# A change to a kernel

A Trainium2 kernel in raw Bass. Each change is traced through the code before it is run; then its result is given, and at the end why.

## The inputs

From the reference program:

~~~python
kernel_name = 'mk_sandwich_d1_jaxref_r4_687e42'
~~~

The reference program's inputs, by name, type and shape:

~~~text
L0_attn_x: float32 [8, 512, 256]
L0_attn_W_in: float32 [1088, 256]
L0_attn_dw_weight: float32 [512, 4]
L0_attn_dw_bias: float32 [512]
L0_attn_W_bc: float32 [4096, 512]
L0_attn_W_out: float32 [256, 512]
L0_attn_skip: float32 [512]
L0_attn_A_log: float32 [32, 32]
L0_attn_dt_bias: float32 [32]
L0_ffn_W1: float32 [1024, 256]
L0_ffn_b1: float32 [1024]
L0_ffn_W2: float32 [256, 1024]
L0_ffn_b2: float32 [256]
~~~

## The kernel

This version passes the check below. Parts that the changes do not touch are left out, as marked.

~~~python
from contextlib import ExitStack
import concourse.bass as bass
from concourse import mybir
F32 = mybir.dt.float32
ALU = mybir.AluOpType
ACT = mybir.ActivationFunctionType
AX = mybir.AxisListType
P = 128
B, T, D = 8, 512, 256
TT = T // P
KD = D // P
DI = 512
KI = DI // P
H, N, DH = 32, 32, 16
HP = P // N
HG = H // HP
NJ = 4
# ... lines 18 to 24 stand in the diff
EXP_CAP = 2e4
TINY = 1e-12
class Signal:
    def __init__(self, ctx, nc, name, per, step=1, credited=True):
        self.sem, self.per, self.step = ctx.enter_context(nc.semaphore(name)), per, step
        self.given = per if credited else 0
    def at(self, b, item):
        return (b * self.per + self.given + item + 1) * self.step
class Own:
    def __init__(self, sem):
        self.sem, self.n = sem, 0
    def one(self):
        self.n += 1
        return 1
# ... lines 39 to 42 left out
def project(nc, a, dram):
    with ExitStack() as ctx:
        def sb(name, shape):
            return ctx.enter_context(nc.sbuf_tensor(name, shape, F32))
        def sem(name):
            return ctx.enter_context(nc.semaphore(name))
        ident = sb("p_ident", [P, P])
# ... lines 50 to 62 left out
        conv = sb("conv", [P, KI, T])
        val = sb("val", [P, KI, T])
        gate = sb("gate", [P, KI, T])
# ... lines 66 to 76 stand in the diff
        ps_w = [ctx.enter_context(nc.psum_tensor(f"ps_w{k}", [P, T], F32)) for k in range(BANKS)]
        ps_l = ctx.enter_context(nc.psum_tensor("ps_l", [P, T], F32))
# ... lines 79 to 84 stand in the diff
        xn_ready = sig("xn_ready", TT)
        var_ready = sig("var_ready", 1)
        sd_ready = sig("sd_ready", 1)
# ... lines 88 to 109 left out
        with nc.Block() as block:
            @block.sync
            def _(sp):
                for dst, src in ((ident, a["ident"]), (taps, a["taps"]), (dw_bias, a["dw_bias"]),
                                 (skip, a["skip"]), (dt_bias, a["dt_bias"])):
                    sp.dma_start(dst.ap(), src).then_inc(consts_in, 16)
                sp.dma_start(w_in.ap(), a["w_inT"].rearrange("(k p) o -> p k o", p=P)).then_inc(consts_in, 16)
                for s in (compact_in, steps_stored, val_stored, gate_stored, svg_stored, u_stored):
                    sp.sem_inc(s.sem, s.given * s.step)
                with sp.Fori(0, B) as b:
                    sp.wait_ge(logit_ready.sem, logit_ready.at(b, 0))
                    for n in range(2):
                        sp.dma_start(compact[:, n, :], logits[n * H:(n + 1) * H, :].rearrange("h (c t) -> h c t", c=TT)
                                     ).then_inc(compact_in.sem, compact_in.step)
                    sp.wait_ge(gate_ready.sem, gate_ready.at(b, KI - 1))
                    sp.dma_start(dram["gateT"][b], gate.ap()).then_inc(gate_stored.sem, gate_stored.step)
                    sp.wait_ge(val_ready.sem, val_ready.at(b, KI - 1))
                    sp.dma_start(dram["valT"][b], val.ap()).then_inc(val_stored.sem, val_stored.step)
                    sp.wait_ge(steps_ready.sem, steps_ready.at(b, 0))
                    for name, src in (("n_alpha", n_alpha.ap()), ("beta", beta.ap()), ("dt", dt.ap()),
# ... lines 130 to 136 stand in the diff
                    sp.wait_ge(u_ready.sem, u_ready.at(b, TT - 1))
                    sp.dma_start(dram["u"][b], u.ap()).then_inc(u_stored.sem, u_stored.step)
                for s in (steps_stored, val_stored, gate_stored, svg_stored, u_stored):
                    sp.wait_ge(s.sem, s.at(B - 1, s.per - 1))
            @block.gpsimd
            def _(pool):
                with pool.Fori(0, B) as b:
# ... lines 144 to 146 left out
            def _(pe):
                for s in (xT_made, logit_made, tile_made, u_made):
                    pe.sem_inc(s.sem, s.given * s.step)
                pe.wait_ge(consts_in, 96)
                def transpose_xn(b):
                    pe.wait_ge(xn_ready.sem, xn_ready.at(b, TT - 1))
                    pe.wait_ge(xnT_ready.sem, xnT_ready.at(b, -1))
                    for k in range(KD):
                        for t in range(TT):
                            mm = pe.transpose(ps_x[k][:, t * P:(t + 1) * P], xn[:, t, k * P:(k + 1) * P], ident.ap())
                    mm.then_inc(xT_made.sem, xT_made.step)
                def tile(b, i):
# ... lines 159 to 164 left out
                    col = (DI + i * P) if i < KI else (i - KI) * P
                    for k in range(KD):
                        mm = pe.matmul(ps_w[i % BANKS].ap(), w_in[:, k, col:col + P], xnT[:, k, :],
                                       start=(k == 0), stop=(k == KD - 1))
                    mm.then_inc(tile_made.sem, tile_made.step)
                def body(b, last):
                    pe.wait_ge(xnT_ready.sem, xnT_ready.at(b, KD - 1))
                    pe.wait_ge(logit_ready.sem, logit_ready.at(b, -1))
                    for k in range(KD):
                        mm = pe.matmul(ps_l[0:2 * H, :], w_in[:, k, 2 * DI:2 * DI + 2 * H], xnT[:, k, :],
# ... lines 175 to 181 left out
                    for t in range(TT):
                        pe.wait_ge(val_ready.sem, val_ready.at(b, KI - 1))
                        pe.wait_ge(u_ready.sem, u_ready.at(b, t - 2))
                        for k in range(KI):
                            mm = pe.transpose(ps_u[t % 2][:, k * P:(k + 1) * P], val[:, k, t * P:(t + 1) * P], ident.ap())
# ... lines 187 to 239 left out
            def _(dve):
# ... lines 241 to 285 left out
                def step_sizes(b):
                    dve.wait_ge(one_ez_ready.sem, one_ez_ready.at(b, 0))
                    dve.wait_ge(steps_stored.sem, steps_stored.at(b, -1))
                    dve.tensor_scalar(kd.ap(), w.ap(), 1.0, TINY, ALU.subtract, ALU.max).then_inc(own.sem, own.one())
                    dve.wait_ge(own.sem, own.n)
                    dve.reciprocal(dt.ap(), kd.ap()).then_inc(own.sem, own.one())
                    dve.wait_ge(own.sem, own.n)
                    dve.tensor_tensor(dt.ap(), dt.ap(), ez.ap(), ALU.mult).then_inc(own.sem, own.one())
                    dve.wait_ge(exps_ready.sem, exps_ready.at(b, 2))
                    dve.tensor_scalar(kd.ap(), ek.ap(), 1.0, 1.0 / K_MAX, ALU.add, ALU.mult).then_inc(own.sem, own.one())
                    dve.wait_ge(own.sem, own.n)
                    dve.tensor_tensor(dt.ap(), dt.ap(), lz.ap(), ALU.mult).then_inc(own.sem, own.one())
                    dve.reciprocal(kd.ap(), kd.ap()).then_inc(own.sem, own.one())
                    dve.wait_ge(own.sem, own.n)
                    dve.tensor_scalar(dt.ap(), dt.ap(), DT_MIN, DT_MAX, ALU.max, ALU.min).then_inc(own.sem, own.one())
                    dve.wait_ge(own.sem, own.n)
                    dve.tensor_tensor(kd.ap(), kd.ap(), dt.ap(), ALU.mult).then_inc(own.sem, own.one())
# ... lines 303 to 315 stand in the diff
                    if not last:
                        layernorm(b + 1)
                    dve.wait_ge(val_ready.sem, val_ready.at(b, -1))
# ... lines 319 to 324 left out
                    for i in range(KI):
                        dve.wait_ge(val_ready.sem, val_ready.at(b, i))
                        dve.scalar_tensor_tensor(out=svg[:, i, :], in0=val[:, i, :], scalar=skip[:, i:i + 1],
                                                 in1=gate[:, i, :], op0=ALU.mult, op1=ALU.mult).then_inc(svg_ready.sem, svg_ready.step)
# ... lines 329 to 335 left out
                over_rows(dve, body)
def mix(nc, a, dram):
# ... lines 338 to 346 stand in the diff
        def ps(name):
            return ctx.enter_context(nc.psum_tensor("m_ps_" + name, [P, T], F32))
        def sem(name):
            return ctx.enter_context(nc.semaphore("m_" + name))
        def sig(name, per, step=1, credited=True):
            return Signal(ctx, nc, "m_" + name, per, step, credited)
# ... lines 353 to 367 stand in the diff
        raw = [sb(f"raw{s}", [P, NJ, T]) for s in range(2)]
        sq = sb("sq", [P, 2, T])
        scale = sb("scale", [P, NJ, T])
        rows_ = sb("rows", [P, T])
        compact = sb("compact", [P, SEG])
        factor = sb("factor", [P, SEG])
        k = [sb(f"k{s}", [P, 2, T]) for s in range(2)]
# ... lines 375 to 395 stand in the diff
        val_in = sig("val_in", 1, 16)
        u_in = [sig(f"u_in{s}", HG // 2, 16) for s in range(2)]
# ... lines 398 to 407 left out
        a_made = sig("a_made", HG * NJ)
        raw_ready = sig("raw_ready", HG * NJ)
        sq_ready = sig("sq_ready", HG * NJ)
        sums_made = sig("sums_made", HG * NJ)
# ... lines 412 to 415 left out
        scale_in = sig("scale_in", HG * HP, 16)
        scaled = sig("scaled", HG)
# ... lines 418 to 449 stand in the diff
                def heads(name, b, h, groups):
                    return dram[name][b].rearrange("(g h) t -> h g t", h=HP)[h, groups]
                def load_u(b, group):
                    heads_of_group = slice(group * HP * DH, (group + 1) * HP * DH)
                    sp.dma_start(u[:, group % 2], dram["u"][b][:, :, heads_of_group]
                                 ).then_inc(u_in[group % 2].sem, u_in[group % 2].step)
                def load_n_alpha(b, half):
                    groups = slice(half * HALF, (half + 1) * HALF)
                    for h in range(HP):
                        sp.dma_start(shear[h * N:(h + 1) * N, 1, groups, :],
                                     spread(heads("n_alpha", b, h, groups))).then_inc(n_alpha_in[half].sem, n_alpha_in[half].step)
                def load_beta(b, group):
                    for h in range(HP):
                        sp.dma_start(shear[h * N:(h + 1) * N, 0, group, :],
                                                           spread(dram["beta"][b, group * HP + h])).then_inc(beta_in[group].sem, beta_in[group].step)
                def load_e_end(b):
                    for h in range(HP):
                        sp.dma_start(e_end[h * N:(h + 1) * N, 0, :, :], spread(heads("e_end", b, h, slice(0, HG)))).then_inc(e_end_in.sem, e_end_in.step)
# ... lines 468 to 471 left out
                                     spread(dram["gd"][b, group * HP + h])).then_inc(d.sem, d.step)
# ... lines 473 to 508 left out
                def body(b, last):
                    for group in range(HG):
# ... lines 511 to 515 left out
                        if not last:
                            if group % HALF == 0:
                                sp.wait_ge(stepped.sem, stepped.at(b, group // HALF))
                                load_n_alpha(b + 1, group // HALF)
                            if group == LAST - 1:
                                sp.wait_ge(a_made.sem, a_made.at(b, HG * NJ - 1))
                                sp.dma_start(valT.ap(), dram["valT"][b + 1]).then_inc(val_in.sem, val_in.step)
                            load_beta(b + 1, group)
                        if not (last and group >= LAST - 1):
                            sp.wait_ge(coef_ready.sem, coef_ready.at(b, group))
                            load_gd(*((b, group + 2) if group < LAST - 1 else (b + 1, group + 2 - HG)))
                        if ahead:
                            sp.wait_ge(y_made.sem, y_made.at(b, group - 1))
# ... lines 529 to 531 left out
                    if not last:
                        load_e_end(b + 1)
                over_rows(sp, body)
            @block.tensor
            def _(pe):
                for s in (a_made, sums_made, g_made, kT_made, dX_made, y_made):
                    pe.sem_inc(s.sem, s.given * s.step)
                pe.wait_ge(consts_in, 80)
                pe.wait_ge(const_set, 5)
                def products(b, group, js):
                    for j in js:
# ... lines 543 to 546 left out
                        for kt in range(KI):
                            mm = pe.matmul(ps_a[j % 2].ap(), w_bc[:, j, kt, :], valT[:, kt, :],
                                           start=(kt == 0), stop=(kt == KI - 1))
                        mm.then_inc(a_made.sem, a_made.step)
                        if j:
                            sum_squares(b, group, j - 1)
                def sum_squares(b, group, j):
                    pe.wait_ge(sq_ready.sem, sq_ready.at(b, group * NJ + j))
# ... lines 555 to 607 stand in the diff
                                heads = slice(h * N, (h + 1) * N)
# ... lines 609 to 615 stand in the diff
                inner(0, 0, True)
                def body(b, last):
                    for group in range(HG):
                        more = not (last and group >= LAST - 1)
# ... lines 620 to 624 left out
                        if not (last and group == LAST):
# ... lines 626 to 628 left out
            def _(act):
# ... lines 630 to 643 left out
                def evacuate(b, group, j, loads=True):
# ... lines 645 to 647 left out
                    act.wait_ge(a_made.sem, a_made.at(b, group * NJ + j))
                    act.wait_ge(sums_made.sem, sums_made.at(b, group * NJ + j - 2))
                    act.activation(sq[:, j % 2, :], ps_a[j % 2].ap(), ACT.Square).then_inc(sq_ready.sem, sq_ready.step)
                    act.activation(raw[s][:, j, :], ps_a[j % 2].ap(), ACT.Copy).then_inc(raw_ready.sem, raw_ready.step)
# ... lines 652 to 654 left out
                def norms(b, group):
                    act.wait_ge(sums_made.sem, sums_made.at(b, group * NJ + NJ - 1))
                    act.wait_ge(compact_in.sem, compact_in.at(b, group * NJ - 1))
                    act.activation(rows_.ap(), ps_s.ap(), ACT.Sqrt).then_inc(norm_ready.sem, norm_ready.step)
                def copy_kT(b, group):
# ... lines 660 to 666 stand in the diff
                    act.activation(y.ap(), ps_y.ap(), ACT.Copy).then_inc(y_ready.sem, y_ready.step)
                    act.wait_ge(y_ready.sem, y_ready.at(b, group))
                    for h in range(HP):
                        act.dma_start(dram["yT"][b, group, h * DH:(h + 1) * DH, :],
                                      y[h * N:h * N + DH, :]).then_inc(y_stored.sem, y_stored.step)
# ... lines 672 to 721 left out
            def _(dve):
                for s in (stepped, sum_ready, rows_ready, scaled, raw_used, k_ready, q_ready, g_ready, dX_ready,
                          coef_ready, X_ready):
                    dve.sem_inc(s.sem, s.given * s.step)
                dve.memset(one.ap(), 1.0).then_inc(const_set, 1)
                dve.memset(e_end.ap(), 1.0).then_inc(const_set, 1)
                dve.memset(factor.ap(), 1.0).then_inc(const_set, 1)
                dve.memset(ps_y.ap(), 0.0).then_inc(const_set, 1)
                dve.memset(carry.ap(), 1.0).then_inc(const_set, 1)
                own = Own(own_dve)
                dve.wait_ge(const_set, 5)
                dve.memset(carry[:, :, 0:1], 0.0).then_inc(own.sem, own.one())
                for row in range(2):
                    for comp in range(2):
                        dve.memset(psi[:, row, comp, :, :, 0:1], 1.0 if row == comp else 0.0).then_inc(own.sem, own.one())
                dve.wait_ge(own.sem, own.n)
# ... lines 738 to 746 stand in the diff
                    dve.wait_ge(beta_scaled.sem, beta_scaled.at(b, half * HALF + HALF - 1))
                    dve.wait_ge(stepped.sem, stepped.at(b, half - 1))
                    dve.wait_ge(raw_used.sem, raw_used.at(b - 1, half * HALF + HALF - 1))
                    dve.wait_ge(coef_ready.sem, coef_ready.at(b - 1, half * HALF + HALF - 1))
                def step_psi(b, half, first, last):
                    for i in range(first, last):
                        t = i // 2
                        if i:
# ... lines 755 to 761 stand in the diff
                                                    prod[:, :, ::-1, :], ALU.add)
                            ins.then_inc(steps.sem, steps.one()) if t < C - 1 else ins.then_inc(stepped.sem, stepped.step)
                def step_rows(b, half, t):
                    before = steps.n
                    for row in range(2):
                        if t:
                            dve.wait_ge(steps.sem, before if row else before - 1)
                        dve.tensor_tensor(prod[:, row], psi_t[half][:, row, :, :, t], shear_t[half][:, :, :, t],
                                          ALU.mult).then_inc(steps.sem, steps.one())
                    for row in range(2):
                        dve.wait_ge(steps.sem, before + 1 + row)
                        ins = dve.tensor_tensor(psi_t[half][:, row, :, :, t + 1], psi_t[half][:, row, :, :, t],
                                                prod[:, row, ::-1, :], ALU.add)
                        ins.then_inc(steps.sem, steps.one()) if row == 0 or t < C - 1 else ins.then_inc(stepped.sem, stepped.step)
# ... lines 776 to 786 left out
                def scales(b, group, between):
                    dve.wait_ge(compact_in.sem, compact_in.at(b, (group + 1) * NJ - 1))
                    dve.tensor_scalar(compact.ap(), compact.ap(), NORM_EPS, None, ALU.add).then_inc(own.sem, own.one())
                    between(1)
                    dve.wait_ge(own.sem, own.n)
                    dve.reciprocal(compact.ap(), compact.ap()).then_inc(own.sem, own.one())
                    between(1)
                    dve.wait_ge(factor_in.sem, factor_in.at(b, 3 * (group + 1) - 1))
                    dve.wait_ge(own.sem, own.n)
                    dve.tensor_tensor(compact.ap(), compact.ap(), factor.ap(), ALU.mult).then_inc(rows_ready.sem, rows_ready.step)
                    between(1)
                start_psi(0, 0)
                for t in range(C):
                    if t == C // 2:
                        scales(0, 0, lambda n: None)
                    step_rows(0, 0, t)
                log_sum(0, 0)
                clear_counts()
                def body(b, last):
                    dve.wait_ge(e_end_in.sem, e_end_in.at(b, HP - 1))
                    for group in range(HG):
# ... lines 808 to 814 stand in the diff
                            nonlocal done
                            n = min(n, end_at - done)
                            if n and done == 0:
# ... lines 818 to 834 stand in the diff
                        b_scaled = own.n
                        advance(1)
                        dve.wait_ge(raw_ready.sem, raw_ready.at(b, group * NJ + 3))
                        dve.tensor_tensor(r4[:, 2:4, :], r4[:, 2:4, :], scale[:, 2:4, :], ALU.mult).then_inc(scaled.sem, scaled.step)
# ... lines 839 to 845 stand in the diff
                        kz_made = own.n
                        advance(1)
                        dve.tensor_tensor(by_chunk(kt), over_rows_of(r4[:, 1, :]),
                                          psi[:, :, 1, group, :, 1:], ALU.mult).then_inc(own.sem, own.one())
                        kx_made = own.n
                        advance(1)
                        dve.wait_ge(scaled.sem, scaled.at(b, group))
                        dve.wait_ge(det_ready.sem, det_ready.at(b, group))
                        dve.tensor_tensor(r4[:, 2:4, :], r4[:, 2:4, :],
                                          det[s].ap().unsqueeze(1).to_broadcast([P, 2, T]), ALU.mult).then_inc(own.sem, own.one())
                        c_scaled = own.n
                        advance(1)
                        dve.wait_ge(own.sem, kx_made)
                        dve.tensor_tensor(k[s].ap(), k[s].ap(), kt.ap(), ALU.add).then_inc(k_ready.sem, k_ready.step)
                        advance(1)
                        dve.wait_ge(own.sem, c_scaled)
                        dve.wait_ge(k_ready.sem, k_ready.at(b, group))
                        dve.tensor_tensor(by_chunk(kt), over_rows_of(r4[:, 2, :]),
                                          psi[:, :, 1, group, :, 1:], ALU.mult).then_inc(own.sem, own.one())
                        advance(1)
                        dve.tensor_tensor(by_chunk(q[s])[:, ::-1], over_rows_of(r4[:, 3, :]),
                                          psi[:, :, 0, group, :, 1:], ALU.mult).then_inc(raw_used.sem, raw_used.step)
                        cz_made = own.n
                        advance(1)
                        dve.wait_ge(own.sem, cz_made)
                        dve.wait_ge(raw_used.sem, raw_used.at(b, group))
                        dve.tensor_tensor(q[s][:, 0, :], kt[:, 1, :], q[s][:, 0, :], ALU.subtract).then_inc(own.sem, own.one())
                        advance(1)
# ... lines 874 to 910 stand in the diff
                                advance(1)
                                dve.wait_ge(own.sem, v_made)
                            into = V.ap() if c else dX[:, 0]
                            dve.tensor_tensor(cross.ap(), coef[:, :, :, c].unsqueeze(3).to_broadcast([P, 2, 2, DH]),
                                              into.unsqueeze(1).to_broadcast([P, 2, 2, DH]), ALU.mult).then_inc(own.sem, own.one())
                            cross_made = own.n
                            advance(1)
                            dve.wait_ge(own.sem, cross_made)
# ... lines 919 to 928 stand in the diff
    F32R = mybir.dt.float32r
    with ExitStack() as ctx:
        def sb(name, shape, dt=F32):
            return ctx.enter_context(nc.sbuf_tensor("f_" + name, shape, dt))
        def sem(name):
            return ctx.enter_context(nc.semaphore("f_" + name))
        def sig(name, per, step=1, credited=True):
            return Signal(ctx, nc, "f_" + name, per, step, credited)
        ident = sb("ident", [P, P])
# ... lines 938 to 949 left out
        half = sb("half", [P, 2])
# ... lines 951 to 961 left out
        on = sb("on", [P, TT, D])
# ... lines 963 to 970 left out
        ps_o = [ctx.enter_context(nc.psum_tensor(f"f_ps_o{k}", [P, 2, D], F32)) for k in range(2)]
        ps_x = [ctx.enter_context(nc.psum_tensor(f"f_ps_x{k}", [P, T], F32)) for k in range(KD)]
        ps_h = [ctx.enter_context(nc.psum_tensor(f"f_ps_h{k}", [P, T], F32)) for k in range(2)]
        ps_2 = [ctx.enter_context(nc.psum_tensor(f"f_ps_2{k}", [P, 2, D], F32)) for k in range(2)]
        consts_in = sem("consts_in")
        weights_in = sem("weights_in")
        const_set = sem("const_set")
        sums_made = sem("sums_made")
# ... lines 979 to 995 left out
        g_ready = sig("g_ready", KF)
# ... lines 997 to 1011 left out
        with nc.Block() as block:
# ... lines 1013 to 1057 left out
            def _(pe):
# ... lines 1059 to 1061 left out
                def project_out(b, s, t):
# ... lines 1063 to 1065 left out
                    for k in range(KI):
                        mm = pe.matmul(ps_o[t // 2][:, t % 2, :], y[s][:, k, t * P:(t + 1) * P], w_out[:, k, :],
# ... lines 1068 to 1070 left out
                def transpose_xn(b):
                    pe.wait_ge(xn_ready.sem, xn_ready.at(b, 0))
                    pe.wait_ge(xl_ready.sem, xl_ready.at(b, -1))
                    for k in range(KD):
                        for t in range(TT):
                            mm = pe.transpose(ps_x[k][:, t * P:(t + 1) * P], xn[:, t, k * P:(k + 1) * P], ident.ap())
# ... lines 1077 to 1086 left out
                def body(b, s, i, left):
                    pe.wait_ge(xl_ready.sem, xl_ready.at(b, KD - 1))
                    for f in range(KF):
                        pe.wait_ge(g_ready.sem, g_ready.at(b, f - 2))
                        for k in range(KD):
                            for part in (xh, xl):
                                mm = pe.matmul(ps_h[f % 2].ap(), t1[:, k, f * P:(f + 1) * P], part[:, k, :],
# ... lines 1094 to 1102 left out
                    for t in range(TT):
                        for f in range(KF):
                            for part in (gh, gl):
                                mm = pe.matmul(ps_2[t // 2][:, t % 2, :], part[:, f, t * P:(t + 1) * P], t2[:, f, :],
                                               start=(f == 0 and part is gh), stop=(f == KF - 1 and part is gl),
                                               skip_group_check=True)
# ... lines 1109 to 1162 left out
            def _(dve):
# ... lines 1164 to 1232 left out
                def body(b, s, i, left):
# ... lines 1234 to 1254 left out
                    dve.reciprocal(rstd[2].ap(), sd[2].ap()).then_inc(own.sem, own.one())
# ... lines 1256 to 1259 left out
                    dve.tensor_tensor(res.ap(), x1[s].ap(), o2.ap(), ALU.add).then_inc(res_ready.sem, res_ready.step)
# ... lines 1261 to 1263 left out
                rows(dve, body)
def build(nc, a, out):
    def scratch(name, *shape):
# ... lines 1267 to 1273 stand in the diff
    }
    project(nc, a, dram)
    mix(nc, a, dram)
    ffn(nc, a, dram, out)
_OUTS = [((B, T, D), "float32")]
def kernel(L0_attn_x, L0_attn_W_in, L0_attn_dw_weight, L0_attn_dw_bias, L0_attn_W_bc, L0_attn_W_out, L0_attn_skip,
# ... lines 1280 to 1287 left out
    steps = w_in[2 * DI:].reshape(H, 2, D)
# ... lines 1289 to 1313 left out
~~~

## The check

Each version is built for the chip and then run in the instruction-level simulator with its race detector on. The run must end, and the outputs must be finite and agree with the reference within bounds. A version can fail by a data race, a semaphore race, a deadlock, NaN or inf, wrong values, a read of memory that it has not written, or a refusal by the build. The simulator fills memory that was never written with NaN and refuses most reads of bytes that still belong to an earlier tile.

## Change 1, to the kernel above

~~~diff
--- before.py
+++ after.py
@@ -18,7 +18,9 @@
 TAPS = 4
 FF = 1024
 KF = FF // P
-C = P
+C = 64
+NC = T // C
+PAIRS = NC // 2
 LN_EPS = 1e-5
 NORM_EPS = 1e-8
 DT_MIN, DT_MAX, K_MAX = 1e-4, 0.1, 0.5
@@ -66,11 +68,12 @@
         svg = sb("svg", [P, KI, T])
         u = sb("p_u", [P, TT, DI])
         logits = sb("logits", [2 * H, T])
-        compact = sb("p_compact", [P, 2, C])
+        compact = sb("p_compact", [P, 2, P])
         ez, ek, lz, w, dt, kd, zero, e_inv, n_alpha, beta = (
-            sb(name, [P, C]) for name in ("ez", "ek", "lz", "w", "dt", "kd", "zero", "e_inv", "n_alpha", "beta"))
-        gd = sb("gd", [P, C])
-        E = sb("E", [P, C + 1])
+            sb(name, [P, P]) for name in ("ez", "ek", "lz", "w", "dt", "kd", "zero", "e_inv", "n_alpha", "beta"))
+        gd = sb("gd", [P, P])
+        E = sb("E", [P, 2, C + 1])
+        e_last = sb("e_last", [P, 2])
         eps = sb("p_eps", [P, 1])
         ps_x = [ctx.enter_context(nc.psum_tensor(f"ps_x{k}", [P, T], F32)) for k in range(KD)]
         BANKS = 3
@@ -79,6 +82,8 @@
         ps_u = [ctx.enter_context(nc.psum_tensor(f"ps_u{k}", [P, T], F32)) for k in range(2)]
         def sig(name, per, step=1, credited=True):
             return Signal(ctx, nc, "p_" + name, per, step, credited)
+        def halves(v):
+            return v.ap().rearrange("p (c t) -> p c t", c=2)
         consts_in = sem("p_consts_in")
         const_set = sem("p_const_set")
         x_in = sig("x_in", 1, 16, credited=False)
@@ -130,7 +135,7 @@
                                       ("e_inv", e_inv.ap()), ("gd", gd.ap())):
                         sp.dma_start(dram[name][b].rearrange("h (c t) -> (h c) t", c=TT), src
                                      ).then_inc(steps_stored.sem, steps_stored.step)
-                    sp.dma_start(dram["e_end"][b].rearrange("h (c o) -> (h c) o", o=1), e_inv[:, C - 1:C]
+                    sp.dma_start(dram["e_end"][b].rearrange("h (c o) -> (h c) o", o=2), e_last.ap()
                                  ).then_inc(steps_stored.sem, steps_stored.step)
                     sp.wait_ge(svg_ready.sem, svg_ready.at(b, KI - 1))
                     sp.dma_start(dram["svgT"][b], svg.ap()).then_inc(svg_stored.sem, svg_stored.step)
@@ -303,13 +308,16 @@
                     dve.wait_ge(own.sem, own.n)
                     dve.tensor_scalar(kd.ap(), kd.ap(), 1.0, None, ALU.add).then_inc(own.sem, own.one())
                     dve.wait_ge(own.sem, own.n)
-                    dve.tensor_tensor_scan(E[:, 1:], kd.ap(), zero.ap(), 1.0, ALU.mult, ALU.add).then_inc(own.sem, own.one())
-                    dve.wait_ge(own.sem, own.n)
-                    dve.reciprocal(e_inv.ap(), E[:, 1:]).then_inc(own.sem, own.one())
-                    dve.tensor_tensor(beta.ap(), dt.ap(), E[:, 0:C], ALU.mult).then_inc(own.sem, own.one())
+                    for c in range(2):
+                        dve.tensor_tensor_scan(E[:, c, 1:], halves(kd)[:, c, :], halves(zero)[:, c, :], 1.0,
+                                               ALU.mult, ALU.add).then_inc(own.sem, own.one())
+                    dve.wait_ge(own.sem, own.n)
+                    dve.reciprocal(halves(e_inv), E[:, :, 1:]).then_inc(own.sem, own.one())
+                    dve.tensor_tensor(halves(beta), halves(dt), E[:, :, 0:C], ALU.mult).then_inc(own.sem, own.one())
                     dve.wait_ge(own.sem, own.n)
                     dve.scalar_tensor_tensor(out=n_alpha.ap(), in0=dt.ap(), scalar=-1.0, in1=e_inv.ap(),
                                              op0=ALU.mult, op1=ALU.mult).then_inc(own.sem, own.one())
+                    dve.tensor_copy(e_last.ap(), halves(e_inv)[:, :, C - 1]).then_inc(own.sem, own.one())
                     dve.wait_ge(own.sem, own.n)
                     dve.tensor_tensor(gd.ap(), n_alpha.ap(), beta.ap(), ALU.mult).then_inc(steps_ready.sem, steps_ready.step)
                 def body(b, last):
@@ -338,9 +346,7 @@
     LAST = HG - 1
     HALF = HG // 2
     SEG = NJ * HP * T // P
-    STEPS = (33, 33, 33, 29)
-    MID_STEPS, LATE_STEPS = 18, 6
-    assert sum(STEPS) == C
+    STEPS = C // HALF
     with ExitStack() as ctx:
         def sb(name, shape):
             return ctx.enter_context(nc.sbuf_tensor("m_" + name, shape, F32))
@@ -353,15 +359,14 @@
         ident = sb("ident", [P, P])
         head_sum = sb("head_sum", [P, N])
         causal = sb("causal", [P, C])
-        head_block = sb("head_block", [P, HP, DH])
-        carry = sb("carry", [P, TT, C])
+        carry = sb("carry", [P, NC, C])
         A = sb("A", [P, HG])
         nA = sb("nA", [P, HG])
         one = sb("one", [P, 1])
-        psi = sb("psi", [P, 2, 2, HG, TT, C + 1])
+        psi = sb("psi", [P, 2, 2, HG, NC, C + 1])
         shear = sb("shear", [P, 2, HG, T])
-        prod = sb("prod", [P, 2, 2, HALF * TT])
-        e_end = sb("e_end", [P, 2, HG, TT])
+        prod = sb("prod", [P, 2, 2, HALF * NC])
+        e_end = sb("e_end", [P, 2, HG, NC])
         w_bc = sb("w_bc", [P, NJ, KI, P])
         valT = sb("valT", [P, KI, T])
         u = sb("u", [P, 2, TT, HP * DH])
@@ -375,21 +380,20 @@
         q = [sb(f"q{s}", [P, 2, T]) for s in range(2)]
         det = [sb(f"det{s}", [P, T]) for s in range(2)]
         kt = sb("kt", [P, 2, T])
-        g = sb("g", [P, HP, T])
-        kT = sb("kT", [P, 2, (TT - 1) * P])
-        dX = sb("dX", [P, TT - 1, 2, DH])
-        X = sb("X", [P, TT - 1, 2, DH])
+        g = sb("g", [P, HP, PAIRS * C])
+        kT = sb("kT", [P, 2, T])
+        dX = sb("dX", [P, NC - 1, 2, DH])
+        X = sb("X", [P, NC - 1, 2, DH])
         cross = sb("cross", [P, 2, 2, DH])
         V = sb("V", [P, 2, DH])
-        end = sb("end", [P, 2, TT])
-        coef = sb("coef", [P, 2, 2, TT])
+        end = sb("end", [P, 2, NC])
+        coef = sb("coef", [P, 2, 2, NC])
         y = sb("y", [P, T])
         ps_a = [ps(f"a{n}") for n in range(2)]
         ps_s = ps("s")
-        ps_g = [ps(f"g{n}") for n in range(HP)]
+        ps_g = ctx.enter_context(nc.psum_tensor("m_ps_g", [P, HP, T], F32))
         ps_y = ps("y")
-        KW = (TT - 1) * P
-        ps_dX = ps_y[:, 0:(TT - 1) * 2 * DH]
+        ps_dX = ps_y[:, 0:(NC - 1) * 2 * DH]
         consts_in = sem("consts_in")
         const_set = sem("const_set")
         w_in = [sig(f"w_in{j}", HG, 16) for j in range(NJ)]
@@ -418,32 +422,34 @@
         raw_used = sig("raw_used", HG)
         k_ready = sig("k_ready", HG)
         q_ready = sig("q_ready", HG)
-        g_made = sig("g_made", HG * HP)
-        g_ready = sig("g_ready", HG * HP)
+        g_made = sig("g_made", HG)
+        g_ready = sig("g_ready", HG * 2)
         kT_made = sig("kT_made", HG * 2)
         kT_ready = sig("kT_ready", HG * 2)
         dX_made = sig("dX_made", HG)
         dX_ready = sig("dX_ready", HG)
         coef_ready = sig("coef_ready", HG)
-        X_ready = sig("X_ready", HG * (TT - 1))
+        X_ready = sig("X_ready", HG * (NC - 1))
         y_made = sig("y_made", HG)
         y_ready = sig("y_ready", HG)
         y_stored = sig("y_stored", HG * HP, 16)
         steps_dve, own_dve = sem("steps_dve"), sem("own_dve")
         def chunks(v):
-            return v.rearrange("p (c t) -> p c t", c=TT)
+            return v.rearrange("p (c t) -> p c t", c=NC)
         def by_chunk(v):
-            return v.ap().rearrange("p r (c t) -> p r c t", c=TT)
+            return v.ap().rearrange("p r (c t) -> p r c t", c=NC)
         def over_rows_of(v):
-            return chunks(v).unsqueeze(1).to_broadcast([P, 2, TT, C])
+            return chunks(v).unsqueeze(1).to_broadcast([P, 2, NC, C])
         def spread(src, parts=N):
             return src.unsqueeze(0).to_broadcast([parts, *src.shape])
         with nc.Block() as block:
             @block.sync
             def _(sp):
-                for dst, name in ((ident, "ident"), (head_sum, "head_sum"), (causal, "causal"), (A, "a_log")):
+                for dst, name in ((ident, "ident"), (head_sum, "head_sum"), (A, "a_log")):
                     sp.dma_start(dst.ap(), a[name]).then_inc(consts_in, 16)
-                sp.dma_start(head_block.ap().rearrange("p h d -> p (h d)"), a["head_block"]).then_inc(consts_in, 16)
+                for odd in range(2):
+                    half = slice(odd * C, (odd + 1) * C)
+                    sp.dma_start(causal[half, :], a["causal"][half, half]).then_inc(consts_in, 16)
                 for s in (*w_in, val_in, *u_in, *n_alpha_in, *beta_in, *gd_in, e_end_in, factor_in, compact_in, rows_stored,
                           scale_in):
                     sp.sem_inc(s.sem, s.given * s.step)
@@ -555,53 +561,62 @@
                     pe.wait_ge(norm_ready.sem, norm_ready.at(b, group - 1))
                     pe.matmul(ps_s[j * N:(j + 1) * N, :], head_sum.ap(), sq[:, j % 2, :],
                               start=True, stop=True, skip_group_check=True).then_inc(sums_made.sem, sums_made.step)
+                def rows_of(c):
+                    return slice(c % 2 * C, (c % 2 + 1) * C)
                 def scores(s):
-                    for c in range(TT):
-                        cols = slice(c * C, (c + 1) * C)
+                    for c in range(NC):
+                        cols, into = slice(c * C, (c + 1) * C), slice(c // 2 * C, (c // 2 + 1) * C)
                         for part in range(2):
                             for h in range(HP):
                                 heads = slice(h * N, (h + 1) * N)
-                                mm = pe.matmul(ps_g[h][:, cols], k[s][heads, part, cols], q[s][heads, part, cols],
+                                mm = pe.matmul(ps_g[rows_of(c), h, into], k[s][heads, part, cols], q[s][heads, part, cols],
                                                start=(part == 0), stop=(part == 1), skip_group_check=True)
-                                if c == TT - 1 and part == 1:
-                                    mm.then_inc(g_made.sem, g_made.step)
+                    mm.then_inc(g_made.sem, g_made.step)
+                def chunk_states(s, odd):
+                    for c in range(odd, NC - 1, 2):
+                        for part in range(2):
+                            for h in range(HP):
+                                col, heads = (c * 2 + part) * DH, slice(c // 2 * P + h * N, c // 2 * P + (h + 1) * N)
+                                mm = pe.matmul(ps_y[h * N:(h + 1) * N, col:col + DH], kT[rows_of(c), part, heads],
+                                               u[rows_of(c), s, c // 2, h * DH:(h + 1) * DH], start=True, stop=True,
+                                               skip_group_check=True)
+                    return mm
                 def inner(b, group, ahead):
                     s = group % 2
                     pe.wait_ge(k_ready.sem, k_ready.at(b, group))
-                    pe.wait_ge(g_ready.sem, g_ready.at(b, group * HP - 1))
+                    pe.wait_ge(g_ready.sem, g_ready.at(b, group * 2 - 1))
                     for part in range(2):
-                        for c in range(TT - 1):
-                            mm = pe.transpose(ps_g[part][:, c * P:(c + 1) * P],
-                                              k[s][:, part, c * C:(c + 1) * C], ident.ap())
+                        for pair in range(PAIRS):
+                            mm = pe.transpose(ps_g[:, part, pair * P:(pair + 1) * P],
+                                              k[s][:, part, pair * P:(pair + 1) * P], ident.ap())
                         mm.then_inc(kT_made.sem, kT_made.step)
                     if ahead:
                         sum_squares(b, group + 1, NJ - 1)
                     pe.wait_ge(kT_ready.sem, kT_ready.at(b, group * 2 + 1))
                     pe.wait_ge(u_in[s].sem, u_in[s].at(b, group // 2))
                     pe.wait_ge(y_ready.sem, y_ready.at(b, group - 1))
-                    for c in range(TT - 1):
-                        for part in range(2):
-                            for h in range(HP):
-                                col = (c * 2 + part) * DH
-                                mm = pe.matmul(ps_y[h * N:(h + 1) * N, col:col + DH],
-                                               kT[:, part, c * P + h * N:c * P + (h + 1) * N],
-                                               u[:, s, c, h * DH:(h + 1) * DH], start=True, stop=True,
-                                               skip_group_check=True)
-                    mm.then_inc(dX_made.sem, dX_made.step)
+                    pe.wait_ge(consts_in, 80)
+                    chunk_states(s, 0)
                     pe.wait_ge(q_ready.sem, q_ready.at(b, group))
                     scores(s)
+                    chunk_states(s, 1).then_inc(dX_made.sem, dX_made.step)
+                def inner_outputs(s, odd):
+                    for c in range(odd, NC, 2):
+                        for h in range(HP):
+                            mm = pe.matmul(ps_y[h * N:h * N + DH, c * C:(c + 1) * C],
+                                           u[rows_of(c), s, c // 2, h * DH:(h + 1) * DH],
+                                           g[rows_of(c), h, c // 2 * C:(c // 2 + 1) * C],
+                                           start=(c == 0), stop=True, skip_group_check=True)
+                    return mm
                 def outputs(b, group):
                     s = group % 2
-                    pe.wait_ge(g_ready.sem, g_ready.at(b, group * HP + HP - 1))
+                    pe.wait_ge(g_ready.sem, g_ready.at(b, group * 2 + 1))
                     pe.wait_ge(dX_ready.sem, dX_ready.at(b, group))
-                    for c in range(TT):
-                        cols = slice(c * C, (c + 1) * C)
-                        if c == TT - 1:
-                            pe.wait_ge(X_ready.sem, X_ready.at(b, (group + 1) * (TT - 1) - 1))
-                        for h in range(HP):
-                            pe.matmul(ps_y[h * N:h * N + DH, cols], u[:, s, c, h * DH:(h + 1) * DH], g[:, h, cols],
-                                      start=(c == 0), stop=False, skip_group_check=True)
-                    for c in range(1, TT):
+                    pe.wait_ge(consts_in, 80)
+                    inner_outputs(s, 0)
+                    pe.wait_ge(X_ready.sem, X_ready.at(b, (group + 1) * (NC - 1) - 1))
+                    pe.wait_ge(consts_in, 80)
+                    for c in range(1, NC):
                         cols = slice(c * C, (c + 1) * C)
                         for part in range(2):
                             for h in range(HP):
@@ -609,7 +624,7 @@
                                 mm = pe.matmul(ps_y[h * N:h * N + DH, cols], X[heads, c - 1, part, :],
                                                q[s][heads, part, cols], start=False, stop=(part == 1),
                                                skip_group_check=True)
-                    mm.then_inc(y_made.sem, y_made.step)
+                    inner_outputs(s, 1).then_inc(y_made.sem, y_made.step)
                 products(0, 0, range(NJ))
                 sum_squares(0, 0, NJ - 1)
                 products(0, 1, range(NJ))
@@ -660,7 +675,7 @@
                     for part in range(2):
                         act.wait_ge(kT_made.sem, kT_made.at(b, group * 2 + part))
                         act.wait_ge(dX_made.sem, dX_made.at(b, group - 1))
-                        act.activation(kT[:, part, :], ps_g[part][:, 0:KW], ACT.Copy).then_inc(kT_ready.sem, kT_ready.step)
+                        act.activation(kT[:, part, :], ps_g[:, part, :], ACT.Copy).then_inc(kT_ready.sem, kT_ready.step)
                 def store_y(b, group):
                     act.wait_ge(y_made.sem, y_made.at(b, group))
                     act.wait_ge(y_stored.sem, y_stored.at(b, group * HP - 1))
@@ -738,9 +753,9 @@
                 dve.sem_clear(own.sem)
                 own.n = 0
                 steps = Own(steps_dve)
-                psi_t = [psi.ap().rearrange("p r k g c t -> p r k (g c) t")[:, :, :, n * HALF * TT:(n + 1) * HALF * TT, :]
+                psi_t = [psi.ap().rearrange("p r k g c t -> p r k (g c) t")[:, :, :, n * HALF * NC:(n + 1) * HALF * NC, :]
                          for n in range(2)]
-                shear_t = [shear.ap().rearrange("p k g (c t) -> p k (g c) t", c=TT)[:, :, n * HALF * TT:(n + 1) * HALF * TT, :]
+                shear_t = [shear.ap().rearrange("p k g (c t) -> p k (g c) t", c=NC)[:, :, n * HALF * NC:(n + 1) * HALF * NC, :]
                            for n in range(2)]
                 def start_psi(b, half):
                     dve.wait_ge(n_alpha_in[half].sem, n_alpha_in[half].at(b, HP - 1))
@@ -755,7 +770,7 @@
                             dve.wait_ge(steps.sem, steps.n)
                         if i % 2 == 0:
                             dve.tensor_tensor(prod.ap(), psi_t[half][:, :, :, :, t],
-                                              shear_t[half][:, :, :, t].unsqueeze(1).to_broadcast([P, 2, 2, HALF * TT]),
+                                              shear_t[half][:, :, :, t].unsqueeze(1).to_broadcast([P, 2, 2, HALF * NC]),
                                               ALU.mult).then_inc(steps.sem, steps.one())
                         else:
                             ins = dve.tensor_tensor(psi_t[half][:, :, :, :, t + 1], psi_t[half][:, :, :, :, t],
@@ -808,7 +823,7 @@
                         s = group % 2
                         r4 = raw[s]
                         psi_b, half, slot = (b, 1, group) if group < HALF else (b + 1, 0, group - HALF)
-                        done, end_at = 2 * sum(STEPS[:slot]), 2 * sum(STEPS[:slot + 1])
+                        done, end_at = 2 * slot * STEPS, 2 * (slot + 1) * STEPS
                         if last and half == 0:
                             done = end_at
                         def advance(n):
@@ -818,17 +833,6 @@
                                 start_psi(psi_b, half)
                             step_psi(psi_b, half, done, done + n)
                             done += n
-                        def advance_rows(n):
-                            nonlocal done
-                            if done < end_at:
-                                advance(done % 2)
-                            for i in range(min(n, end_at - done) // 2):
-                                if i == 0:
-                                    dve.wait_ge(steps.sem, steps.n)
-                                if done == 0:
-                                    start_psi(psi_b, half)
-                                step_rows(psi_b, half, done // 2)
-                                done += 2
                         dve.wait_ge(scale_in.sem, scale_in.at(b, (group + 1) * HP - 1))
                         dve.wait_ge(raw_ready.sem, raw_ready.at(b, group * NJ + 1))
                         dve.tensor_tensor(r4[:, 0:2, :], r4[:, 0:2, :], scale[:, 0:2, :], ALU.mult).then_inc(own.sem, own.one())
@@ -839,7 +843,7 @@
                         advance(1)
                         dve.wait_ge(own.sem, b_scaled)
                         dve.wait_ge(kT_made.sem, kT_made.at(b, 2 * (group - 2) + 1))
-                        dve.wait_ge(g_made.sem, g_made.at(b, (group - 1) * HP - 1))
+                        dve.wait_ge(g_made.sem, g_made.at(b, group - 2))
                         dve.wait_ge(y_made.sem, y_made.at(b, group - 2))
                         dve.tensor_tensor(by_chunk(k[s]), over_rows_of(r4[:, 0, :]),
                                           psi[:, :, 0, group, :, 0:C], ALU.mult).then_inc(own.sem, own.one())
@@ -874,37 +878,33 @@
                         dve.tensor_tensor(q[s][:, 1, :], q[s][:, 1, :], kt[:, 0, :], ALU.subtract).then_inc(q_ready.sem, q_ready.step)
                         advance(1)
                         det_end = chunks(det[s].ap())[:, :, C - 1]
-                        dve.tensor_tensor(end.ap(), det_end.unsqueeze(1).to_broadcast([P, 2, TT]), e_end[:, :, group, :],
+                        dve.tensor_tensor(end.ap(), det_end.unsqueeze(1).to_broadcast([P, 2, NC]), e_end[:, :, group, :],
                                           ALU.mult).then_inc(own.sem, own.one())
                         end_made = own.n
                         advance(1)
                         dve.wait_ge(own.sem, end_made)
                         dve.tensor_tensor(coef.ap(), psi[:, ::-1, ::-1, group, :, C].rearrange("p r k c -> p k r c"),
-                                          end.ap().unsqueeze(2).to_broadcast([P, 2, 2, TT]),
+                                          end.ap().unsqueeze(2).to_broadcast([P, 2, 2, NC]),
                                           ALU.mult).then_inc(coef_ready.sem, coef_ready.step)
                         advance(1)
-                        def mask(h):
-                            dve.wait_ge(g_made.sem, g_made.at(b, group * HP + h))
-                            dve.wait_ge(y_made.sem, y_made.at(b, group - 1))
-                            dve.tensor_tensor(chunks(g[:, h, :]), chunks(ps_g[h].ap()),
-                                              causal.ap().unsqueeze(1).to_broadcast([P, TT, C]),
+                        if not (last and group == LAST):
+                            scales(b, group + 1, advance)
+                        dve.wait_ge(y_made.sem, y_made.at(b, group - 1))
+                        for two in range(2):
+                            heads = slice(two * 2, two * 2 + 2)
+                            dve.wait_ge(g_made.sem, g_made.at(b, group))
+                            dve.tensor_tensor(g[:, heads, :].rearrange("p h (c t) -> p h c t", c=PAIRS),
+                                              ps_g[:, heads, 0:PAIRS * C].rearrange("p h (c t) -> p h c t", c=PAIRS),
+                                              causal.ap().unsqueeze(1).unsqueeze(1).to_broadcast([P, 2, PAIRS, C]),
                                               ALU.mult).then_inc(g_ready.sem, g_ready.step)
                             advance(1)
-                        advance_rows(MID_STEPS)
-                        for h in range(2):
-                            mask(h)
-                        advance_rows(LATE_STEPS)
-                        if not (last and group == LAST):
-                            scales(b, group + 1, advance)
                         dve.wait_ge(dX_made.sem, dX_made.at(b, group))
                         dve.tensor_copy(dX.ap().rearrange("p c r d -> p (c r d)"), ps_dX).then_inc(dX_ready.sem, dX_ready.step)
                         advance(1)
-                        for h in range(2, HP):
-                            mask(h)
                         dve.wait_ge(dX_ready.sem, dX_ready.at(b, group))
                         dve.wait_ge(coef_ready.sem, coef_ready.at(b, group))
                         dve.wait_ge(y_made.sem, y_made.at(b, group - 1))
-                        for c in range(TT - 1):
+                        for c in range(NC - 1):
                             if c:
                                 dve.tensor_tensor(V.ap(), dX[:, c], X[:, c - 1], ALU.add).then_inc(own.sem, own.one())
                                 v_made = own.n
@@ -919,10 +919,10 @@
                             flat = cross.ap().rearrange("p o i d -> p (o i) d")
                             dve.tensor_tensor(X[:, c], flat[:, 0:4:3], flat[:, 1:3], ALU.subtract).then_inc(X_ready.sem, X_ready.step)
                             advance(1)
-                            dve.wait_ge(X_ready.sem, X_ready.at(b, group * (TT - 1) + c))
+                            dve.wait_ge(X_ready.sem, X_ready.at(b, group * (NC - 1) + c))
                         if not (last and group == LAST):
                             log_sum(b, group + 1)
-                        advance_rows(end_at - done)
+                        advance(end_at - done)
                     clear_counts()
                 over_rows(dve, body)
 def ffn(nc, a, dram, out):
@@ -1267,7 +1267,7 @@
         return nc.dram_tensor("scratch_" + name, shape, F32, kind="Internal").ap()
     dram = {
         "n_alpha": scratch("n_alpha", B, H, T), "beta": scratch("beta", B, H, T), "dt": scratch("dt", B, H, T),
-        "e_inv": scratch("e_inv", B, H, T), "gd": scratch("gd", B, H, T), "e_end": scratch("e_end", B, H, TT),
+        "e_inv": scratch("e_inv", B, H, T), "gd": scratch("gd", B, H, T), "e_end": scratch("e_end", B, H, NC),
         "valT": scratch("valT", B, P, KI, T), "gateT": scratch("gateT", B, P, KI, T),
         "svgT": scratch("svgT", B, P, KI, T), "u": scratch("u", B, P, TT, DI),
         "norm": scratch("norm", 2, NJ * HP, T), "yT": scratch("yT", B, HG, HP * DH, T),
~~~

### Trace

1. Hunks in order.
- Constants: C = 64, NC = 8, PAIRS = 4.
- project tiles: `compact` stays [P, 2, P], `ez`…`gd` stay [P, P]; `E` [P, 2, 65]; new `e_last` [P, 2]; `halves` view.
- `e_end` store reads `e_last`; scans split in two; copy into `e_last`.
- mix: STEPS = 16; `head_block` gone; `carry`, `psi`, `prod`, `e_end`, `dX`, `X`, `end`, `coef` sized by NC; `g` [P, 4, 256]; `kT` [P, 2, 512].
- `ps_g` one tensor [P, 4, 512]; `ps_dX` 224 columns.
- `g_made` per 8, `g_ready` per 16, `X_ready` per 56; `causal` loaded as two DMAs.
- PE: `scores`, `chunk_states`, `inner_outputs` use row halves `rows_of(c)`; `dX_made`, `y_made` moved.
- ACT `copy_kT` reads 512 columns; DVE stepping, mask, X loop; scratch `e_end` [B, H, 8].

2. project. Partition (h c) holds 128 tokens, two chunks of 64. `E[:, :, 0:C]` reads column 0 of both halves. Its initialisation lies in lines left out. The diff lists every changed line, so a former `E[:, 0:1]` memset now covers half 0 only, while a whole-tile memset covers both. The printed lines do not decide it. The `e_last` copy follows the `own` wait on the reciprocal; the `own.n` wait precedes `gd`, whose `steps_ready` gates the DMA. The overwrite waits on `steps_stored.at(b, -1)`. `e_end` index c*2+o is the chunk number. Closed.

3. Counts. `consts_in`: 3 + 2 DMAs = 80, matching `wait_ge(consts_in, 80)`. STEPS: 4 slots × 32 half-steps = 128 = 2C. `advance` calls per group number up to 12 + 3 + 3 + 20; `min(n, end_at - done)` clamps them and `advance(end_at - done)` finishes. `stepped` fires at t = 63. `causal[64:128]` takes `a["causal"][64:128, 64:128]`, the same triangle. `psi` is 2·2·8·8·65·4 = 66,560 B against 66,048 B; `kT` grows 1 KiB, `g` shrinks 4 KiB. PSUM: 2 + 1 + 4 + 1 = 8 banks.

4. `scores` tiles. c = 0: out `ps_g[0:64, h, 0:64]`, K = 32 at row h·32, M = 64. c = 1: partitions 64:128, same columns. c = 7: 64:128, columns 192:256. Bank h is written only from row tile h. `start` at part 0 clears bank h on two quadrants; part 1 of the same c follows before the next c, so the sum holds. The mask reads columns 0:256 on all partitions, all written.

5. Are `ps_g` accesses ordered? Transposes wait `g_ready.at(b, group*2 - 1)`, both masks of the previous group. `scores` follows the `kT_ready.at(b, group*2+1)` wait, so ACT has left banks 0 and 1. ACT reads bank 0 while PE transposes into bank 1: different banks. Masks wait `g_made.at(b, group)`, posted on the last score matmul; the Trainium skill's "TensorE: Matmul & The Clock Gate" states matmuls complete in program order. `g` overwrite waits `y_made.at(b, group-1)`, now on the last `inner_outputs(s, 1)` matmul, the last reader. `k[s]` overwrite waits `g_made.at(b, group-2)`, the last group with that slot. Each pair has its line.

6. `chunk_states` values. `kT[rows_of(c), part, pair*128 + h*32 …]` is the token half of pair c//2, matching `u[rows_of(c), s, c//2]`. c = 0: columns 0:32; c = 1: 32:64; c = 6: 192:224; c = 7 unused. All 224 columns are written on 128 partitions. The DVE copy waits `dX_made`, posted after the odd pass; `kT` overwrite waits `dX_made.at(b, group-1)`.

7. Row tiles into bank `ps_y`. The Trainium skill's "PSUM — Partial Sum Buffer" states that different row tiles may not write one bank at once and that a collision is per bank × quadrant. Even chunks use rows 0:64, odd chunks rows 64:128, both into every quadrant h of `ps_y`. Between `chunk_states(s, 0)` and `chunk_states(s, 1)` stand the `q_ready` wait and 64 score matmuls; neither wait depends on the even pass. The separation is issue distance only.

8. `outputs`. `inner_outputs(s, 0)` writes quadrant h from row tile 0:64, for each h, last at c = 6, h = 3. The X matmuls follow: `X[heads]`, K = 32 at row h·32, into quadrant h, first c = 1, h = 0. For h = 2, 3 the writer changes from rows 0:64 to rows 64:96 and 96:128, disjoint array rows, same bank and quadrant. The wait `X_ready` is posted by DVE, which depends on `dX_ready` and `coef_ready`, not on `inner_outputs`. `pe.wait_ge(consts_in, 80)` is long satisfied and marks no PE completion. Then `inner_outputs(s, 1)` follows the X matmul c = 7, part 1 with nothing between: X wrote quadrants 0 and 1 from rows 0:32 and 32:64 three and two matmuls earlier; the new one writes quadrant 0 from rows 64:128, column 64:128. These row groups are disjoint.

9. Was this present before? There, the `u`/`g` matmuls used all 128 rows, which overlap every X row group, and X matmuls went to one quadrant per row group. Disjoint row tiles in one bank × quadrant are new. The placement of the three `consts_in` waits, at changes of tile shape, suggests a PE wait is meant as a divider; none stands between the X loop and `inner_outputs(s, 1)`, nor between `scores` and the odd pass. The measured collision is stated for row tiles of one tiling mode; here K is 32 against 64. For a change of mode the Trainium skill does not say. Within one mode, the only pairs are even against odd passes; inside `inner` and inside `outputs` they are separated by a full run of K = 32 matmuls (64 in `inner`, 56 in `outputs`).

10. Accumulation bits in `outputs`. c = 0 with `start` clears all four quadrants, one per h. c = 2, 4, 6 overwrite on clear bits. X matmuls accumulate on even c ≥ 2, overwrite on odd c at part 0, add at part 1. `inner_outputs(s, 1)` with `start=False` adds onto odd columns. Stale `dX` data in columns 0:224 is overwritten on the 16 stored rows. Next group's `chunk_states` waits `y_ready.at(b, group-1)`. `stop=True` followed by more accumulation changes nothing on the chip. Values are right.

11. Order and deadlock. DVE: `q_ready`, scales, `g_made`, masks, `dX_made`, X loop. PE: `k_ready`, `kT_ready`, `q_ready`, scores, odd pass, then `g_ready`, `dX_ready`, `X_ready`. `scales(b, group+1)` now precedes the masks; it needs `compact_in`, fed by `sum_squares(b, group+1, 3)`, issued before `scores`, through ACT `norms` and SP. SP and ACT order is left out. `X_ready.at(b, (group+1)*7 - 1)` matches 7 posts. Removed `advance_rows` took only `steps` waits that `step_psi` repeats. DVE masks banks 0–3 while PE writes `ps_y`: separate banks.

12. Weighing. No printed count, value or cross-engine pair fails. The riskiest new access is the K = 64 writes into `ps_y` beside K = 32 writes from disjoint rows (step 8); same-mode row tiles are kept apart by the even/odd split, with the X loop and `scores` between. Second is column 0 of `E[:, 1]` under unseen initialisation. Neither is shown certain by printed lines. The forecast is a pass, with a bank conflict or an unwritten read as the alternatives.

Verdict before the run: it passes the check (chance of passing: 55 in 100).

### Result

The version failed with a data race.

~~~text
PsumBankConflict: PSUM bank conflict (core 0): PE WRITE(m_ps_y) and the earlier PE WRITE(m_ps_y) both use PSUM bank 7, partitions 0-31, and nothing orders them: the earlier instruction is PE instruction #413 and engine PE is only synchronized with PE instructions through #383. PSUM collision: two Tensor Engine matmuls from different row tiles (stationary operands at SBUF partitions 0 and 64, tiling mode 64x32) write the same PSUM bank quadrant (partitions 0-31 and 0-31) without ordering. The PE array runs different row tiles of one tiling mode concurrently; on trn2 this is NRT error 1004 (PSUM_COLLISION) at 4 or more fp32 columns per matmul and silently wrong sums at 1-2 columns.
Prior Instruction I-1701 :  PE Matmult out=[dt.float32@m_ps_y_set+208:[[512, 32], [1, 16]]] in=[dt.float32@m_u_set+192:[[512, 64], [1, 16]], dt.float32@m_kT_set+896:[[1024, 64], [1, 32]]] start_tensor_calc=True stop_tensor_calc=True tile_size=(64, 32) tile_position=(0, 0) 
Current Instruction I-1770 :  PE Matmult out=[dt.float32@m_ps_y_set+32:[[512, 32], [1, 16]]] in=[dt.float32@m_u_set+32768:[[512, 64], [1, 16]], dt.float32@m_kT_set+65536:[[1024, 64], [1, 32]]] start_tensor_calc=True stop_tensor_calc=True tile_size=(64, 32) tile_position=(64, 0) 
~~~

## Trying a fix

Step 7 found it: earlier #413 is the even pass at column 208 (`c` = 6), the current write is odd at column 32 (`c` = 1), and PE is synchronized only through #383. Step 8's `outputs` has the same slip. Both need waits on PE completions; `consts_in` gives none.

~~~diff
--- before.py
+++ after.py
@@ -432,4 +432,5 @@
         X_ready = sig("X_ready", HG * (NC - 1))
         y_made = sig("y_made", HG)
+        pass_made = sig("pass_made", HG * 2, credited=False)
         y_ready = sig("y_ready", HG)
         y_stored = sig("y_stored", HG * HP, 16)
@@ -600,4 +601,5 @@
                     pe.wait_ge(q_ready.sem, q_ready.at(b, group))
                     scores(s)
+                    pe.wait_ge(g_made.sem, g_made.at(b, group))
                     chunk_states(s, 1).then_inc(dX_made.sem, dX_made.step)
                 def inner_outputs(s, odd):
@@ -614,5 +616,6 @@
                     pe.wait_ge(dX_ready.sem, dX_ready.at(b, group))
                     pe.wait_ge(consts_in, 80)
-                    inner_outputs(s, 0)
+                    inner_outputs(s, 0).then_inc(pass_made.sem, pass_made.step)
+                    pe.wait_ge(pass_made.sem, pass_made.at(b, group * 2))
                     pe.wait_ge(X_ready.sem, X_ready.at(b, (group + 1) * (NC - 1) - 1))
                     pe.wait_ge(consts_in, 80)
@@ -625,4 +628,6 @@
                                                q[s][heads, part, cols], start=False, stop=(part == 1),
                                                skip_group_check=True)
+                    mm.then_inc(pass_made.sem, pass_made.step)
+                    pe.wait_ge(pass_made.sem, pass_made.at(b, group * 2 + 1))
                     inner_outputs(s, 1).then_inc(y_made.sem, y_made.step)
                 products(0, 0, range(NJ))
~~~

`g_made` is posted by the last score matmul, behind the even pass, and matmuls complete in order, so its wait covers #413. `pass_made` gets two posts per group and closes both changes of row tile in `outputs`. Every wait follows its own post on PE, so none can deadlock. One semaphore is added. The chief remaining risk is a fault hidden so far, such as column 0 of `E[:, 1]`, whose initialisation is left out; a pass is likelier. Chance of passing: 80 in 100.

The patched version passed the check.

The pass confirms that waits on PE's own completions remove the reported conflict; the patched version was not run on a chip. This cures the fault by real ordering. In `outputs`, the wait on `group * 2` already orders even against odd; the one on `group * 2 + 1` adds the X matmuls. Given up is overlap at these joins. The change stays whole.

## Why change 1 failed

The rule comes from the Trainium skill's "PSUM — Partial Sum Buffer": different row tiles may not access one bank at the same time, and software must synchronise them. To the detector, intervening matmuls are distance, not completion. Before the change, state and `u`/`g` matmuls contracted over all 128 rows, one row tile, so neither had an even and an odd half to keep apart. On a chip an overlap gives status 1004.

The trace in hindsight. Step 7 found the pair and left it open: "The separation is issue distance only." Step 9 then counted "a full run of K = 32 matmuls" as separation, and step 12 closed it: "same-mode row tiles are kept apart by the even/odd split". The rule that step 7 cited asks for synchronisation. In the failing version `chunk_states(s, 0)` carried no `then_inc`, and before the odd pass PE waited on no increment of a later matmul either, such as `g_made` on the last score matmul.

Step 12 ranked first the K = 64 writes beside K = 32 writes. The patched version puts a completion wait on both sides of the X loop, so its pass does not tell whether that adjacency needed one. It leaves `E[:, :, 0:C]` unchanged, so that suspicion does not fail the check.

Step 8 miscounts: the X matmuls for h = 0 and 1 are four and three matmuls earlier, not "three and two".

To carry over. When a change lets matmuls from different row tiles of one tiling mode write the same PSUM bank quadrant, as by splitting a contraction into partition halves, look for an explicit PE drain before the second set, or for a PE wait there on an increment posted by the last matmul of the first set or by a later one. A wait on another engine's increment serves too if that engine first waited for such a post, as `dX_ready` does for `dX_made`. To the detector, intervening matmuls, and waits that increments from before the first set already satisfy, are not ordering.
